# A change to a kernel

A Trainium2 kernel in raw Bass. Each change is traced through the code before it is run; then its result is given, and at the end why.

## The inputs

From the reference program:

~~~python
kernel_name = 'mk_decoder_postln_d2_seqx_r8_577a51'
~~~

The reference program's inputs, by name, type and shape:

~~~text
x: float32 [8, 256, 128]
ctx_1024: float32 [8, 512, 128]
L0_attn_ln_att_g: float32 [128]
L0_attn_ln_att_b: float32 [128]
L0_attn_ln_ffn_g: float32 [128]
L0_attn_ln_ffn_b: float32 [128]
L0_attn_att_time_decay: float32 [128]
L0_attn_att_time_first: float32 [128]
L0_attn_att_mix_k: float32 [128]
L0_attn_att_mix_v: float32 [128]
L0_attn_att_mix_r: float32 [128]
L0_attn_att_wk: float32 [128, 128]
L0_attn_att_wv: float32 [128, 128]
L0_attn_att_wr: float32 [128, 128]
L0_attn_att_wo: float32 [128, 128]
L0_attn_ffn_mix_k: float32 [128]
L0_attn_ffn_mix_r: float32 [128]
L0_attn_ffn_wk: float32 [128, 512]
L0_attn_ffn_wv: float32 [512, 128]
L0_attn_ffn_wr: float32 [128, 128]
L0_xattn_q_w: float32 [128, 128]
L0_xattn_k_w: float32 [128, 128]
L0_xattn_norm_w: float32 [128]
L0_xattn_gate_w: float32 [128, 128]
L0_xattn_gate_b: float32 [128]
L0_ffn_Wr: float32 [8, 128]
L0_ffn_W1: float32 [8, 128, 512]
L0_ffn_b1: float32 [8, 512]
L0_ffn_Wo: float32 [512, 128]
L0_ffn_bo: float32 [128]
L0_ffn_gamma: float32 [128]
L0_ffn_beta: float32 [128]
L1_attn_W_attn: float32 [128, 384]
L1_attn_b_attn: float32 [384]
L1_attn_W_proj: float32 [128, 128]
L1_attn_b_proj: float32 [128]
L1_xattn_Wq: float32 [1024, 128]
L1_xattn_bq: float32 [1024]
L1_xattn_Wk: float32 [1024, 128]
L1_xattn_bk: float32 [1024]
L1_xattn_Wv: float32 [1024, 128]
L1_xattn_bv: float32 [1024]
L1_xattn_Wo: float32 [128, 1024]
L1_ffn_Wr: float32 [128, 8]
L1_ffn_br: float32 [8]
L1_ffn_W1: float32 [8, 128, 512]
L1_ffn_b1: float32 [8, 512]
L1_ffn_W2: float32 [8, 512, 128]
L1_ffn_b2: float32 [8, 128]
~~~

## The kernel

This version passes the check below. Parts that the changes do not touch are left out, as marked.

~~~python
from contextlib import ExitStack
import concourse.bass as bass
from concourse import mybir
F32 = mybir.dt.float32
BF16 = mybir.dt.bfloat16
U32 = mybir.dt.uint32
ALU = mybir.AluOpType
ACT = mybir.ActivationFunctionType
AX = mybir.AxisListType
P = 128
D = 128
BATCH, SEQ, CTX = 8, 256, 512
GROUP = 2
# ... lines 14 to 16 left out
QT = SEQ // P
KT = CTX // P
CT = GROUP * KT
LIN = 512
HT = LIN // P
# ... lines 22 to 27 left out
SP_ORDER = (0, 1, 3, 2)
# ... lines 29 to 40 left out
R_B2 = R_B1 + E * HT
# ... lines 42 to 60 left out
):
    with ExitStack() as stack:
# ... lines 63 to 68 left out
        fwv = sb("fwv", [P, HT, D])
# ... lines 70 to 78 left out
        wo0 = sb("wo0", [P, HT, D])
# ... lines 80 to 84 left out
        w2b = sb("w2b", [P, E, HT, D])
# ... lines 86 to 96 left out
        ident = sb("ident", [P, P])
        ident_bf = sb("ident_bf", [P, P], BF16)
        causal = sb("causal", [P, P], BF16)
        before = sb("before", [P, P], BF16)
# ... lines 101 to 153 left out
        big = sb("big", [P, HT, TOK])
        big2 = sb("big2", [P, HT, TOK])
# ... lines 156 to 164 left out
        nmax = sb("nmax", [P, 8])
        rsum = sb("rsum", [P, 2, 8])
        rinv = sb("rinv", [P, 8])
        cross_inv = sb("cross_inv", [P, 2, 8])
        lg = sb("lg", [P, TT, E])
        top = sb("top", [P, TT, E])
        topi = sb("topi", [P, TT, E], U32)
        topf = sb("topf", [P, TT, 2])
        onehot = sb("onehot", [P, TT, PARTS * E])
        ohT = sb("ohT", [PARTS * E, TOK], BF16)
        XE = big2[:, 0:2, :]
        qT, kT = sb("qT", [P, TOK]), sb("kT", [P, TOK])
        V = sb("V", [P, TT, D])
        SP_ = [sparse_c(2 * QUAD, P) for _ in range(2)]
        spT = [sparse_c(2 * TOK) for _ in range(3)]
        km_both = sparse_c(2 * QUAD * P)
        km = [km_both[:, i * QUAD * P:(i + 1) * QUAD * P] for i in range(2)]
        sp_turned = [spT[0], spT[1], spT[2], spT[0], spT[1], km_both, spT[2], spT[0]]
        def by_half(view):
            return view.rearrange("p (w h q) -> p w h q", w=2, h=2 * QUAD)
        s_nmax = sb("s_nmax", [P, TT, NH])
        far_nmax = sb("far_nmax", [P, GROUP, NH])
        O = sb("O", [P, TT, D])
        OT = sb("OT", [P, TOK])
        ctx_rest = ctx[:, KT:CT, :].rearrange("p k d -> p (k d)")
        XTg = ctx_rest[:, 0:GROUP * P].rearrange("p (b h c) -> p b h c", b=GROUP, c=CB)
        Vg = ctx_rest[:, 0:GROUP * P].rearrange("p (b d) -> p b d", b=GROUP)
        Vgb = ctx_rest[:, GROUP * P:2 * GROUP * P].rearrange("p (b h d) -> p b h d", b=GROUP, d=HD)
        far_scores = o_max[:, :, P + 1:2 * P + 1]
        far_keys, G, GT = (v[:, :, 1:P + 1] for v in (o_max, p_num, q_den))
        VQ = (X1[:, :, :], Y[:, :, :], O[:, :, :], OT[:, :].rearrange("p (t d) -> p t d", t=TT))
        cprob, cprobT = cross_c(4, CTX), cross_c(4, CTX)
        QTs = cross_c(2, TOK)
        CTs = cross_c(2, TOK)
        kv_more = sb("kv_more", [P, HT, TOK])
        def by_tile(view):
            return view.rearrange("p (k d) -> p k d", d=P)
        def as_row(view):
            return view[:, :, :].rearrange("p t d -> p (t d)")
        kv_arena = [(cross_c(CTX), cross_c(CTX), cross_c(CTX), cross_c(CTX)) for _ in range(2)]
        KV_HOMES = {
            0: (as_row(X0), qpT[:, :], as_row(nTok), as_row(alpha)),
            1: tuple(big2[:, i, :] for i in range(HT)),
            2: (as_row(rf), qT[:, :], kT[:, :], as_row(V)),
            3: (nT[:, :], OT[:, :], ctx[:, 0:KT, :].rearrange("p k d -> p (k d)"),
                ctx[:, KT:CT, :].rearrange("p k d -> p (k d)")),
            4: tuple(big[:, i, :] for i in range(HT)),
            5: kv_arena[1],
            6: tuple(kv_more[:, i, :] for i in range(HT)),
            7: kv_arena[0],
        }
        def keys_of(j, seq):
            return KV_HOMES[j][seq]
        def values_of(j, seq):
            return by_tile(KV_HOMES[j][GROUP + seq])
        ex1 = sb("ex1", [P, TT, E])
        esum = sb("esum", [P, TT])
        einv = sb("einv", [P, TT])
        A = sb("A", [P, TT, E])
        A_bf = sb("A_bf", [P, TT, E], BF16)
        posA = sb("posA", [P, TT, E])
        disp = mix_c(TT, SLOTS)
        comb = mix_c(TT, SLOTS)
        combT = mix_c(SB, TOK)
        xb = mix_c(GROUP, SLOTS)
        hid = mix_c(2, HT, GROUP * CAP)
        yT = mix_c(GROUP, SLOTS)
        ySl = mix_c(GROUP, SB, D)
        def by_seq(view):
            return view.rearrange("p (b s) -> p b s", b=GROUP)
        def flat(view):
            return view[:, :, :].rearrange("p t d -> p (t d)")
        zk, zv, zr = by_seq(qT[:, :]), by_seq(kT[:, :]), by_seq(qpT[:, :])
        dT, kS, vS = by_seq(flat(O)), by_seq(nT[:, :]), by_seq(flat(V))
        rS, o_new, rec = by_seq(OT[:, :]), by_seq(flat(nTok)), by_seq(flat(alpha))
        ex = [by_seq(big[:, i, :]) for i in range(4)]
        b2v, bv_, t_num, t_den = (by_seq(big2[:, i, :]) for i in range(4))
# ... lines 242 to 247 stand in the diff
            return ps[:, i, :].rearrange("p (b s) -> p b s", b=GROUP)
        psf = ps[:, :, :].rearrange("p b n -> p (b n)")
        rows_loaded, mix_loaded = semaphore("rows_loaded"), semaphore("mix_loaded")
        rec_loaded, weights_loaded = semaphore("rec_loaded"), semaphore("weights_loaded")
        ident_ready, half_turned, half_ready = (semaphore(n) for n in ("ident_ready", "half_turned", "half_ready"))
        half_key_ps, half_key_ready = semaphore("half_key_ps"), semaphore("half_key_ready")
        den_ready = semaphore("den_ready")
        layers_loaded = semaphore("layers_loaded")
        b1_loaded, b1_split, b1_placed = semaphore("b1_loaded"), semaphore("b1_split"), semaphore("b1_placed")
        consts_ready = semaphore("consts_ready")
        wT_ps = semaphore("wT_ps")
        wT_sb = semaphore("wT_sb")
        cols_ready = semaphore("cols_ready")
        x_loaded, ctx_loaded, out_stored = (semaphore(n) for n in ("x_loaded", "ctx_loaded", "out_stored"))
        RNS, LNS = 3, 6
        rvar_ready, rrstd_ready = semaphore("rvar_ready"), semaphore("rrstd_ready")
        var_ready, rstd_ready = semaphore("var_ready"), semaphore("rstd_ready")
        p_ready, tnum_ready = semaphore("p_ready"), semaphore("tnum_ready")
        xhat_ready, hT_ps, hT_ready = semaphore("xhat_ready"), semaphore("hT_ps"), semaphore("hT_ready")
        mix_ready, kvr_ps, kvr_ready = semaphore("mix_ready"), semaphore("kvr_ps"), semaphore("kvr_ready")
        wkv_arg, wkv_exp, change_ready = semaphore("wkv_arg"), semaphore("wkv_exp"), semaphore("change_ready")
        o_max_ready, o_new_ready = semaphore("o_max_ready"), semaphore("o_new_ready")
        vr_mix_ready = semaphore("vr_mix_ready")
        b2v_ready, bv_ready, wkv_ready = semaphore("b2v_ready"), semaphore("bv_ready"), semaphore("wkv_ready")
        att_ps = semaphore("att_ps")
        kf_ps, kf_relu, kf_ready = semaphore("kf_ps"), semaphore("kf_relu"), semaphore("kf_ready")
        rf_ps, rf_ready, ffn_ps = semaphore("rf_ps"), semaphore("rf_ready"), semaphore("ffn_ps")
        LAYERS = 5
        layer_done, out_ready = semaphore("layer_done"), semaphore("out_ready")
        xT_ps, xT_ready = semaphore("xT_ps"), semaphore("xT_ready")
        ctxT_ps, ctxT_ready = semaphore("ctxT_ps"), semaphore("ctxT_ready")
        ssq_ready, rms_ready, nhat_ready = semaphore("ssq_ready"), semaphore("rms_ready"), semaphore("nhat_ready")
        xw_ready = semaphore("xw_ready")
        ntok_ready, nT_ps, nT_ready = semaphore("ntok_ready"), semaphore("nT_ps"), semaphore("nT_ready")
        gate_ps, gate_sum, alpha_ready = semaphore("gate_ps"), semaphore("gate_sum"), semaphore("alpha_ready")
        qp_ps, qp_ready = semaphore("qp_ps"), semaphore("qp_ready")
        lg_ps, lg_max, lg_exp = semaphore("lg_ps"), semaphore("lg_max"), semaphore("lg_exp")
        pT_ps, pT_ready, av_ps = semaphore("pT_ps"), semaphore("pT_ready"), semaphore("av_ps")
        pT_last = semaphore("pT_last")
        route_ps, onehot_ready = semaphore("route_ps"), semaphore("onehot_ready")
        ohT_ps, ohT_ready = semaphore("ohT_ps"), semaphore("ohT_ready")
        pick_ps, xe_ready = semaphore("pick_ps"), semaphore("xe_ready")
        pre_ps, inter_ready, moe_ps = semaphore("pre_ps"), semaphore("inter_ready"), semaphore("moe_ps")
        qkv_ps, qk_ready, v_ready = semaphore("qkv_ps"), semaphore("qk_ready"), semaphore("v_ready")
        km_first, km_ready = semaphore("km_first"), semaphore("km_ready")
        far_keys_ready, far_ps, far_ready = (semaphore(n) for n in ("far_keys_ready", "far_ps", "far_ready"))
        s_ps, s_arg, s_exp = (semaphore(n) for n in ("s_ps", "s_arg", "s_exp"))
        sT_ps, sT_ready = semaphore("sT_ps"), semaphore("sT_ready")
        xg_ready, g_arg, g_exp = (semaphore(n) for n in ("xg_ready", "g_arg", "g_exp"))
        gT_ps, gT_ready = semaphore("gT_ps"), semaphore("gT_ready")
        vq_ready, so_ps, base_ready = semaphore("vq_ready"), semaphore("so_ps"), semaphore("base_ready")
        oT_ready, proj_ps = semaphore("oT_ready"), semaphore("proj_ps")
        NS = 2 * TT
        q_ps, k_ps, vx_ps = semaphore("q_ps"), semaphore("k_ps"), semaphore("vx_ps")
        q_ready, k_ready = semaphore("q_ready"), semaphore("k_ready")
        vx_ready = semaphore("vx_ready")
        c_ps, c_max, c_exp = (semaphore(n) for n in ("c_ps", "c_max", "c_exp"))
        cT_ps, cT_even, cT_odd = semaphore("cT_ps"), semaphore("cT_even"), semaphore("cT_odd")
        o_ps, context_ready = semaphore("o_ps"), semaphore("context_ready")
        wo_ps, wo_added = semaphore("wo_ps"), semaphore("wo_added")
        r1_ps, e1_arg, e1_exp = semaphore("r1_ps"), semaphore("e1_arg"), semaphore("e1_exp")
        two_hot, pos_ps, disp_ready = semaphore("two_hot"), semaphore("pos_ps"), semaphore("disp_ready")
        comb_ready, combT_ps, combT_ready = semaphore("comb_ready"), semaphore("combT_ps"), semaphore("combT_ready")
        xb_ps, xb_ready = semaphore("xb_ps"), semaphore("xb_ready")
        hid_ps, hid_ready = semaphore("hid_ps"), semaphore("hid_ready")
        y_ps, y_ready = semaphore("y_ps"), semaphore("y_ready")
        ysl_ps, ysl_ready, comb_ps = semaphore("ysl_ps"), semaphore("ysl_ready"), semaphore("comb_ps")
        def one_row(v):
            return v.rearrange("(a n) -> a n", a=1)
        def half(w, n):
            return w.rearrange("(t p) n -> p t n", p=P)
        loads = [
            (qw[:, :], q_w), (kw[:, :], k_w), (gw_raw[:, :], gate_w), (wr0_raw[:, :], m0_wr),
            (xw_raw[:, 0, :, :], half(x1_wq, D)), (xw_raw[:, 1, :, :], half(x1_wk, D)),
            (xw_raw[:, 2, :, :], half(x1_wv, D)),
            (xw_raw[:, 3, :, :], x1_wo.rearrange("p (j f) -> p j f", f=P)),
        ]
# ... lines 325 to 336 left out
        rec_loads = [
# ... lines 338 to 340 left out
            (col_rows[R_B1:R_B1 + E * HT, :], m1_b1.rearrange("e (h p) -> (e h) p", p=P)),
# ... lines 342 to 406 left out
        def _(pe):
            def keep_awake(b, count):
                for _ in range(count):
                    pe.transpose(ps[:, b, 2 * P:3 * P], ident[:, :], ident[:, :])
            def turn_seq(src, b, seq):
                for t in range(seq * QT, (seq + 1) * QT):
                    last = pe.transpose(ps[:, b, t * P:(t + 1) * P], src[:, t, :], ident[:, :])
# ... lines 414 to 434 left out
            def set_up(n):
# ... lines 436 to 438 left out
                if n < N_TURNS:
                    for g, src in enumerate(weight_turns[n][0]):
                        k = src.shape[0]
                        last = pe.transpose(ps[:, b, g * P:g * P + k], src, ident[0:k, 0:k])
# ... lines 443 to 457 left out
            def turn_ctx(n, b):
                pe.wait_ge(ctx_loaded, n * 16 + 16)
                for g in range(2):
                    for i in range(4):
                        last = pe.transpose(ps[:, b + g, i * P:(i + 1) * P], ctx[:, 4 * g + i, :], ident[:, :])
# ... lines 463 to 478 left out
            def rec_widen(n, h):
                if h == 0:
                    pe.wait_ge(mix_ready, n * 3 + 2)
                if h == 3:
                    pe.wait_ge(kf_relu, n * HT + 1)
                pe.matmul(bank((6, 7, 5, 6)[h]), fwk[:, h * P:(h + 1) * P], zk[:, :, :], start=True, stop=True)\
                    .then_inc(kf_ps, 1)
            def rec_gate(n):
                pe.wait_ge(mix_ready, n * 3 + 3)
                pe.wait_ge(kf_relu, n * HT + 2)
                token_major(7, zr[:, :, :].rearrange("p b s -> p (b s)"), fwr[:, :]).then_inc(rf_ps, 1)
            def rec_narrow(n, seq):
                pe.wait_ge(kf_ready, n * HT + HT)
                for t in range(seq * QT, (seq + 1) * QT):
                    for h in range(HT):
                        last = pe.matmul(ps[:, 5 + seq, t * D:(t + 1) * D], big2[:, h, t * P:(t + 1) * P],
                                         fwv[:, h, :], start=(h == 0), stop=(h == HT - 1))
# ... lines 496 to 514 left out
            def first_recurrent(n):
# ... lines 516 to 538 left out
                for h in range(HT):
# ... lines 540 to 545 left out
            def memory(it):
# ... lines 547 to 572 left out
                def turn_probs(t):
# ... lines 574 to 577 left out
                    for k in range(KT + t % QT + 1):
                        last = pe.transpose(psf[:, lo + k * P:lo + (k + 1) * P],
                                            prob[:, t % 2, k * P:(k + 1) * P], ident[:, :])
                    last.then_inc(pT_ps, 1)
                def values(t):
                    b, tq = t // QT, t % QT
                    if t == 0:
                        values_read(it, 6, 1)
# ... lines 586 to 590 left out
                    else:
                        pe.wait_ge(pT_last, it + 1)
                    n = KT + tq + 1
                    for k in range(n):
                        v = ctx[:, b * KT + k, :] if k < KT else nTok[:, b * QT + k - KT, :]
                        last = pe.matmul(ps[:, 6 + b, t * D:(t + 1) * D], probT[:, t // (TT - 1), k * P:(k + 1) * P], v,
                                         start=(k == 0), stop=(k == n - 1))
                    return last
                context_logits(0)
                pe.wait_ge(nT_ready, it + 1)
                own_logits(0)
                context_logits(1)
                own_logits(1)
                turned_x_read(it, 1)
                values_read(it, 6, 0)
                token_major(7, XT, gwT[:, :]).then_inc(gate_ps, 1)
                project_v(6, 6, 1)
                for t in range(TT):
                    if t < TT - 1:
                        turn_probs(t)
                    if t + 2 < TT:
                        context_logits(t + 2)
                        own_logits(t + 2)
                    if t == TT - 2:
                        turn_probs(TT - 1)
                    last = values(t)
                    if t % QT == QT - 1:
                        last.then_inc(av_ps, 1)
                project_k(7, 2, 0)
                project_k(7, 3, 1)
                project_v(7, 4, 0)
                project_v(7, 5, 1)
                project_k(0, 1, 0)
            def mixture_top1(it):
                turn_x(it, 2)
                keys_read(it, 7, 0)
                project_k(0, 2, 1)
                turned_x_read(it, 2, 0)
                keys_read(it, 0, 0)
                for t in range(TT):
                    if t == QT:
                        turned_x_read(it, 2, 1)
                    last = pe.matmul(ps[:, 1, t * E:(t + 1) * E], XT[:, t * P:(t + 1) * P], wr0T[:, :],
                                     start=True, stop=True)
                last.then_inc(route_ps, 1)
                values_read(it, 7, 1)
                project_v(0, 5, 0)
                project_v(0, 6, 1)
                project_k(2, 7, 0)
                keys_read(it, 0, 1)
                pe.wait_ge(onehot_ready, it + 1)
                for t in range(TT):
                    last = pe.transpose(ps[0:PARTS * E, 2, t * P:(t + 1) * P], onehot[:, t, :], ident[:, :])
                last.then_inc(ohT_ps, 1)
                def pick_rows(e):
                    pe.matmul(bank(3 + e % 2), pick[:, e, :], ohT[0:E, :], start=True, stop=True)\
                        .then_inc(pick_ps, 1)
                acc = (5, 6, 7, 0)
                pe.wait_ge(layers_loaded, 16 * len(layer_loads))
                project_k(3, 4, 0)
                pe.wait_ge(ohT_ready, it + 1)
                pick_rows(0)
                keys_read(it, 3, 0)
                pick_rows(1)
                for e in range(E):
                    pe.wait_ge(xe_ready, it * E + e + 1)
                    if e == 0:
                        values_read(it, 0, 1)
                    for h in range(HT):
                        last = pe.matmul(bank(acc[h]), w1a[:, e, h * P:(h + 1) * P], XE[:, e % 2, :],
                                         start=(e == 0), stop=(e == E - 1))
                        if e == E - 1:
                            last.then_inc(pre_ps, 1)
                    h = e - 2
                    if 0 <= h < HT:
                        if h == 0:
                            pe.wait_ge(b1_placed, 32)
# ... lines 668 to 677 stand in the diff
                project_k(1, 3, 0)
                project_k(1, 4, 1)
                project_v(1, 5, 0)
                project_v(1, 6, 1)
                project_k(4, 7, 0)
                keys_read(it, 1, 0)
                project_k(4, 3, 1)
                keys_read(it, 1, 1)
                project_v(4, 4, 0)
                values_read(it, 1, 0)
                project_v(4, 5, 1)
            def project_q(it, j, b):
                pe.matmul(bank(b), xwT[:, 0, j, :], XT[:, :], start=True, stop=True).then_inc(q_ps, 1)
            def project_k(j, b, seq):
                pe.matmul(bank(b), xwT[:, 1, j, :], ctxT[:, seq * CTX:(seq + 1) * CTX], start=True, stop=True)\
                    .then_inc(k_ps, 1)
            def project_v(j, b, seq):
                for k in range(KT):
                    c = seq * KT + k
                    last = pe.matmul(ps[:, b, k * P:(k + 1) * P], ctxT[:, c * P:(c + 1) * P], xwT[:, 2, j, :],
                                     start=True, stop=True)
                last.then_inc(vx_ps, 1)
            def keys_read(it, j, seq):
                pe.wait_ge(k_ready, it * (2 * PAIRS) + K_ORDER.index((j, seq)) + 1)
            def values_read(it, j, seq):
                pe.wait_ge(vx_ready, it * (2 * PAIRS) + V_ORDER.index((j, seq)) + 1)
            def sparse_attention(it):
                turn_x(it, 3)
# ... lines 706 to 717 stand in the diff
                                     start=True, stop=True)
                last.then_inc(qkv_ps, 1)
                token_major(7, XT, wattn[:, 2 * D:3 * D]).then_inc(qkv_ps, 1)
                def far_scores_of():
                    pe.wait_ge(far_keys_ready, it + 1)
                    for b in range(GROUP):
                        t = b * QT + 1
                        last = pe.matmul(ps[:, 4, b * P:(b + 1) * P], qT[:, t * P:(t + 1) * P], far_keys[:, b, :],
                                         start=True, stop=True)
                    last.then_inc(far_ps, 1)
                def mask_scores(u):
                    if u >= 2:
                        pe.wait_ge(s_arg, it * UNITS + u - 1)
                    for s in (2 * (u % 2), 2 * (u % 2) + 1):
                        pe.matmul(bank(s), ident_bf[:, :], causal[:, :].unsqueeze(1).to_broadcast([P, QUAD, P]),
                                  start=True, stop=False)
                def scores(u):
                    n = u // 2
                    t = SP_ORDER[n]
                    if n == 0:
                        pe.wait_ge(km_first, it + 1)
                    else:
                        pe.wait_ge(km_ready, it * (TT - 1) + n)
                    for s in (2 * (u % 2), 2 * (u % 2) + 1):
                        r = slice(s * SW, (s + 1) * SW)
                        last = pe.matmul(bank(s), qT[r, t * P:(t + 1) * P],
                                         km[n % 2][r, :], start=False, stop=True)
                    last.then_inc(s_ps, 1)
                def turn_probs(u):
                    pe.wait_ge(s_exp, it * UNITS + u + 1)
                    if u:
                        pe.wait_ge(sT_ready, it * UNITS + u)
                    else:
                        pe.wait_ge(far_ready, it + 1)
                    for i in range(2 * QUAD):
                        for w in range(2):
                            r = slice(w * DK, (w + 1) * DK)
                            last = pe.transpose(ps[:, 4 + w, i * DK:(i + 1) * DK], SP_[u % 2][r, i, :], ident[r, r])
                    last.then_inc(sT_ps, 1)
                def turn_far(n):
# ... lines 758 to 764 stand in the diff
                    else:
                        pe.wait_ge(v_ready, it + 1)
                def values(n, parts=(0, P)):
                    t = SP_ORDER[n]
                    b, far, o = t // QT, t % QT == 1, 6 + n % 2
                    pe.wait_ge(sT_ready, it * UNITS + 2 * n + 2)
# ... lines 771 to 778 stand in the diff
                                r = slice(s * SW, (s + 1) * SW)
                                moving = by_half(sp_turned[2 * n + s // 2])[:, :, (s % 2) * QUAD + i, :]
# ... lines 781 to 786 stand in the diff
                    if P in parts:
                        last.then_inc(so_ps, 1)
                def project(seq):
                    pe.wait_ge(oT_ready, it * TT + (seq + 1) * QT)
                    if seq == 0:
                        pe.wait_ge(s_arg, it * UNITS + UNITS - 1)
                    token_major_seq(1 + seq, qT, wproj[:, :], seq).then_inc(proj_ps, 1)
                pe.wait_ge(qk_ready, it * 2 + 2)
                def masked_scores(u):
                    mask_scores(u)
                    scores(u)
                masked_scores(0)
                masked_scores(1)
                far_scores_of()
                masked_scores(2)
                keep_awake(5, 5)
                turn_probs(0)
                masked_scores(3)
                turn_probs(1)
                masked_scores(4)
                values(0)
                turn_probs(2)
                masked_scores(5)
                turn_probs(3)
                turn_far(1)
                masked_scores(6)
                turn_probs(4)
                masked_scores(7)
                turn_probs(5)
                values(1)
                turn_probs(6)
                turn_far(2)
                values(2, (0,))
                turn_probs(7)
                values(2, (P,))
                project(0)
                values(3)
                pe.wait_ge(s_arg, it * UNITS + UNITS)
                project_v(2, 3, 1)
                project(1)
                project_k(2, 4, 1)
                project_k(3, 5, 1)
                project_v(2, 7, 0)
            def cross_attention(it, more_groups=True):
                turn_x(it, 4)
                def scores(j, t):
                    if t == 0:
                        pe.wait_ge(q_ready, it * PAIRS + j + 1)
                    for h in range(2):
                        r = slice(h * DK, (h + 1) * DK)
                        pe.matmul(bank(2 * (t % 2) + h), QTs[r, j % 2, t * P:(t + 1) * P], keys_of(j, t // QT)[r, :],
                                  start=True, stop=True).then_inc(c_ps, 1)
                def turn_probs(j, t):
                    for h in range(2):
                        pe.wait_ge(c_exp, it * (NS * PAIRS) + j * NS + 2 * t + h + 1)
                        if h == 0:
                            if t == 0 and j >= 2:
                                pe.wait_ge(wo_added, it * (PAIRS - 1) + j - 1)
                            if t or j:
                                pe.wait_ge(cT_even, it * (TT * PAIRS) + j * TT + t)
                                pe.wait_ge(cT_odd, it * (TT * PAIRS) + j * TT + t)
                            else:
                                keys_read(it, 3, 1)
                        for k in range(KT):
                            for u in range(2):
                                r = slice(u * DK, (u + 1) * DK)
                                o = (h * KT + k) * DK
                                last = pe.transpose(ps[:, 4 + u, o:o + DK], cprob[r, 2 * (t % 2) + h, k * P:(k + 1) * P],
                                                    ident[r, r])
                        last.then_inc(cT_ps, 1)
                def turned_read(j, n):
                    for copied in (cT_even, cT_odd):
                        pe.wait_ge(copied, it * (TT * PAIRS) + j * TT + n)
                def values(j, seq):
                    if seq:
                        pe.wait_ge(context_ready, it * (PAIRS * GROUP) + j * GROUP + 1)
                    elif j:
                        pe.wait_ge(context_ready, it * (PAIRS * GROUP) + j * GROUP)
# ... lines 865 to 910 left out
                values_read(it, 2, 0)
# ... lines 912 to 919 left out
                values_read(it, 3, 1)
# ... lines 921 to 934 left out
            def mixture_top2(it, more=True):
# ... lines 936 to 971 left out
                def turn_comb():
# ... lines 973 to 975 left out
                    for k in range(SB):
                        for t in range(TT):
                            n = min(P, SLOTS - k * P)
                            last = pe.transpose(ps[0:n, 5 + k, t * P:(t + 1) * P], comb[:, t, k * P:k * P + n],
                                                ident[:, :])
# ... lines 981 to 983 left out
                def up(e):
                    for h in range(HT):
# ... lines 986 to 988 left out
                def down(e):
# ... lines 990 to 992 left out
                    for h in range(HT):
                        last = pe.matmul(ps[:, 2 + e % 2, 0:W], w2b[:, e, h, :], hid[:, e % 2, h, :],
                                         start=(h == 0), stop=(h == HT - 1))
                    last.then_inc(y_ps, 1)
                if more:
                    values_read(it + 1, 5, 1)
                up(0)
                for e in range(E):
# ... lines 1001 to 1010 left out
                    if more and 3 <= e < 3 + HT // 2:
# ... lines 1012 to 1022 left out
                for b in range(GROUP):
                    for k in range(SB):
                        n = min(P, SLOTS - k * P)
                        last = pe.transpose(ps[0:n, b, k * D:(k + 1) * D], yT[:, b, k * P:k * P + n], ident[:, :])
# ... lines 1027 to 1050 left out
        def _(act):
            def copy(dst, src):
                return act.activation(dst, src, ACT.Copy)
            def set_up(n):
# ... lines 1055 to 1062 left out
                copy(dst, src).then_inc(wT_sb, 1)
# ... lines 1064 to 1068 left out
            def x_turned(it, n):
                for seq in range(GROUP):
                    act.wait_ge(xT_ps, (it * LAYERS + n - 1) * GROUP + seq + 1)
                    r = slice(seq * SEQ, (seq + 1) * SEQ)
                    copy(XT[:, r], ps[:, XT_BANKS[n - 1][seq], r]).then_inc(xT_ready, 1)
            def ctx_turned(n, b):
                for g in range(2):
                    act.wait_ge(ctxT_ps, n * 2 + g + 1)
                    copy(ctxT[:, g * 512:(g + 1) * 512], bank(b + g)).then_inc(ctxT_ready, 1)
# ... lines 1078 to 1081 left out
            def rec_projected(n, i, b):
                act.wait_ge(kvr_ps, n * 3 + i + 1)
                copy((kS, vS)[i][:, :, :], seqs(b)).then_inc(kvr_ready, 1)
# ... lines 1085 to 1094 left out
            def rec_rectify(n, h):
                act.wait_ge(kf_ps, n * HT + h + 1)
# ... lines 1097 to 1105 left out
            def first_key(seq):
                return copy(kS[:, seq, :], ps[:, 6 + seq, seq * SEQ:(seq + 1) * SEQ])
            def first_recurrent(n):
# ... lines 1109 to 1121 left out
                copy(xbv_wide, cols[:, R_XBV:R_XBV + PAIRS].unsqueeze(2).to_broadcast([P, PAIRS, P])).then_inc(cols_ready, 1)
# ... lines 1123 to 1129 left out
                for h in range(HT):
# ... lines 1131 to 1133 left out
            def keys(it, j, b, seq):
                act.wait_ge(k_ps, it * (2 * PAIRS) + K_ORDER.index((j, seq)) + 1)
                act.activation(keys_of(j, seq), bank(b), ACT.Identity, bias=col(R_BK + j)).then_inc(k_ready, 1)
            def context_values(it, j, b, seq):
                act.wait_ge(vx_ps, it * (2 * PAIRS) + V_ORDER.index((j, seq)) + 1)
                copy(values_of(j, seq), tiles(b)).then_inc(vx_ready, 1)
            def memory(it):
# ... lines 1141 to 1146 left out
                    last.then_inc(ssq_ready, 1)
                act.wait_ge(xT_ps, it * (LAYERS * GROUP) + GROUP)
                act.activation(OT[:, :], bank(0), ACT.Identity, scale=col(R_NORMW)).then_inc(xw_ready, 1)
                keys(it, 6, 1, 0)
                copy(XT[:, :], bank(0)).then_inc(xT_ready, GROUP)
                act.wait_ge(qp_ps, it + 1)
                copy(qpT[:, :], bank(3)).then_inc(qp_ready, 1)
                act.wait_ge(nT_ps, it + 1)
                act.activation(nT[:, :], bank(1), ACT.Identity, scale=col(R_NORMW)).then_inc(nT_ready, 1)
                keys(it, 6, 5, 1)
                context_values(it, 6, 7, 0)
                def exps(t):
                    n = CTX + (t % QT + 1) * P
                    act.wait_ge(lg_max, it * TT + t + 1)
                    lo = 2 * (t % 2) * 512
                    act.activation(prob[:, t % 2, 0:n], psf[:, lo:lo + n], ACT.Exp, bias=nmax[:, t:t + 1],
                                   scale=lg_scale[:, t:t + 1], accum_out=rsum[:, 0, t:t + 1]).then_inc(lg_exp, 1)
                exps(0)
                context_values(it, 6, 6, 1)
                exps(1)
                for t in range(TT - 1):
                    n = CTX + (t % QT + 1) * P
                    act.wait_ge(pT_ps, it * TT + t + 1)
                    copy(probT[:, 0, 0:n], psf[:, 4 * 512:4 * 512 + n]).then_inc(pT_ready, 1)
                    if t + 2 < TT:
                        exps(t + 2)
                    if t == QT:
                        act.wait_ge(gate_sum, it + 1)
                        act.activation(alpha[:, :, :], alpha[:, :, :], ACT.Sigmoid).then_inc(alpha_ready, 1)
                keys(it, 7, 2, 0)
                keys(it, 7, 3, 1)
                context_values(it, 7, 4, 0)
                context_values(it, 7, 5, 1)
                keys(it, 0, 1, 0)
            def mixture_top1(it):
                x_turned(it, 2)
                keys(it, 0, 2, 1)
                context_values(it, 0, 5, 0)
                context_values(it, 0, 6, 1)
                keys(it, 2, 7, 0)
                act.wait_ge(ohT_ps, it + 1)
                copy(ohT[:, :], ps[0:PARTS * E, 2, :]).then_inc(ohT_ready, 1)
                keys(it, 3, 4, 0)
                for h, b in enumerate((5, 6, 7, 0)):
                    act.wait_ge(pre_ps, it * HT + h + 1)
                    act.activation(big[:, h, :], bank(b), ACT.Gelu).then_inc(inter_ready, 1)
                keys(it, 1, 3, 0)
                keys(it, 1, 4, 1)
                context_values(it, 1, 5, 0)
                context_values(it, 1, 6, 1)
                keys(it, 4, 7, 0)
                keys(it, 4, 3, 1)
                context_values(it, 4, 4, 0)
                context_values(it, 4, 5, 1)
            def sparse_attention(it):
                act.wait_ge(cols_ready, 6)
                x_turned(it, 3)
                context_values(it, 3, 6, 0)
                act.wait_ge(qkv_ps, it * 4 + 1)
                act.activation(qT[:, :], bank(1), ACT.Identity, bias=battq_scaled[:, 0:1], scale=float(HD) ** -0.5)\
                    .then_inc(qk_ready, 1)
                act.wait_ge(qkv_ps, it * 4 + 2)
                act.activation(kT[:, :], bank(2), ACT.Identity, bias=col(R_BATT + 1)).then_inc(qk_ready, 1)
                def exps(u):
                    act.wait_ge(s_arg, it * UNITS + u + 1)
                    act.activation(SP_[u % 2], SP_[u % 2], ACT.Exp).then_inc(s_exp, 1)
                def turned(u):
                    act.wait_ge(sT_ps, it * UNITS + u + 1)
                    if u in (3, 4):
                        act.wait_ge(so_ps, it * TT + 1)
                    if u == 5:
                        act.wait_ge(s_ps, it * UNITS + UNITS)
                    if u in (6, 7):
                        act.wait_ge(so_ps, it * TT + 2)
                    copy(sp_turned[u], ps[:, 4:6, :].rearrange("p b n -> p (b n)")).then_inc(sT_ready, 1)
                def far_exps(b):
                    act.wait_ge(g_arg, it * GROUP + b + 1)
# ... lines 1224 to 1230 stand in the diff
                turned(0)
                exps(1)
                turned(1)
                exps(2)
                exps(3)
                far_exps(0)
                turned(2)
                exps(4)
                turned(3)
                far_turned(0)
                exps(5)
                far_exps(1)
                turned(4)
                turned(5)
                exps(6)
                exps(7)
                turned(6)
                far_turned(1)
                turned(7)
                context_values(it, 2, 3, 1)
            def cross_attention(it, more_groups=True):
                def queries(j):
                    act.wait_ge(q_ps, it * PAIRS + j + 1)
                    act.activation(QTs[:, j % 2, :], bank(7), ACT.Identity, bias=bq_scaled[:, j:j + 1],
                                   scale=float(DK) ** -0.5).then_inc(q_ready, 1)
                def exps(j, t, h):
                    s = 2 * t + h
                    act.wait_ge(c_max, it * (NS * PAIRS) + j * NS + s + 1)
                    act.activation(cprob[:, 2 * (t % 2) + h, :], bank(2 * (t % 2) + h), ACT.Exp, bias=nmax[:, s:s + 1],
                                   accum_out=rsum[:, j % 2, s:s + 1]).then_inc(c_exp, 1)
                def keep_context(j, seq):
                    act.wait_ge(o_ps, it * (PAIRS * GROUP) + j * GROUP + seq + 1)
                    r = slice(seq * SEQ, (seq + 1) * SEQ)
                    copy(CTs[:, j % 2, r], ps[:, 6, r]).then_inc(context_ready, 1)
                def pair(j):
                    for t in range(TT):
                        nj, nt = (j, t + 1) if t + 1 < TT else (j + 1, 0)
                        if t % 2 == 0:
                            for h in range(2):
                                exps(nj, nt, h)
                        act.wait_ge(cT_ps, it * (NS * PAIRS) + j * NS + 2 * t + 2)
                        copy(cprobT[:, 2 * (t % 2) + 1, :], bank(5)).then_inc(cT_odd, 1)
                        if t == 0 and j:
                            keep_context(j - 1, 1)
                        if t == 1 and j == 0:
                            queries(1)
                        if t % 2 and nj < PAIRS:
                            for h in range(2):
                                exps(nj, nt, h)
                        if t == 2:
                            keep_context(j, 0)
                        if t == 3 and j + 2 < PAIRS:
                            queries(j + 2)
                        if t == 2 and j == 2 and more_groups:
                            rec_turned(it + 1, 1, 7, R_LNG, R_LNB)
                        if t == 2 and j in (3, 4) and more_groups:
                            rec_projected(it + 1, j - 3, 7)
                        if t in (1, 2) and j in (5, 6) and more_groups:
                            rec_exp(it + 1, 2 * (j - 5) + t - 1)
                keys(it, 2, 4, 1)
                keys(it, 3, 5, 1)
                context_values(it, 2, 7, 0)
                x_turned(it, 4)
                queries(0)
                context_values(it, 3, 6, 1)
                exps(0, 0, 0)
                exps(0, 0, 1)
                for j in range(PAIRS):
                    pair(j)
                keep_context(PAIRS - 1, 1)
            def mixture_top2(it, more=True):
                x_turned(it, 5)
                if more:
                    rec_receptance(it + 1, 7)
                    ctx_turned(it + 1, 5)
                act.wait_ge(e1_arg, it + 1)
                act.activation(ex1[:, :, :], ex1[:, :, :], ACT.Exp).then_inc(e1_exp, 1)
# ... lines 1308 to 1312 left out
                for b in range(GROUP):
                    act.wait_ge(xb_ps, it * GROUP + b + 1)
                    copy(xb[:, b, :], ps[:, 3 + b, 0:SLOTS]).then_inc(xb_ready, 1)
                W = GROUP * CAP
                def comb_turned():
                    act.wait_ge(combT_ps, it + 1)
                    for k in range(SB):
                        n = min(P, SLOTS - k * P)
                        last = copy(combT[0:n, k, :], ps[0:n, 5 + k, :])
                    last.then_inc(combT_ready, 1)
                def relu(e):
                    act.wait_ge(hid_ps, it * E + e + 1)
                    for h in range(HT):
                        last = act.activation(hid[:, e % 2, h, :], ps[:, e % 2, h * W:(h + 1) * W], ACT.Relu,
                                              bias=col(R_B1 + e * HT + h))
                    last.then_inc(hid_ready, 1)
                relu(0)
                for e in range(E):
# ... lines 1331 to 1340 left out
                    if more and 3 <= e < 3 + HT // 2:
# ... lines 1342 to 1345 left out
                for b in range(GROUP):
                    act.wait_ge(ysl_ps, it * GROUP + b + 1)
                    for k in range(SB):
                        n = min(P, SLOTS - k * P)
                        last = copy(ySl[0:n, b, k, :], ps[0:n, b, k * D:(k + 1) * D])
# ... lines 1351 to 1362 left out
        def _(pool):
# ... lines 1364 to 1366 left out
            pool.memset(ident[:, :], 0.0)
# ... lines 1368 to 1371 left out
            select(ident[:, :], ALU.not_equal, 1.0, 0, [[-1, P]], 1)
# ... lines 1373 to 1383 left out
            def masks():
# ... lines 1385 to 1389 left out
                for dst, src in ((ident_bf, ident), (causal, causal_f), (before, before_f), (iota_e, iota_ei),
# ... lines 1391 to 1467 left out
            def group(it, more=True):
# ... lines 1469 to 1486 left out
                def keys_of_tile(n):
                    t = SP_ORDER[n]
# ... lines 1489 to 1544 left out
        def _(dve):
# ... lines 1546 to 1643 left out
            def rec_feed(n, last_use_of_x=None):
                for h in range(HT):
                    dve.wait_ge(kf_relu, n * HT + h + 1)
# ... lines 1647 to 1793 left out
            def sparse_attention(it):
                def unit(u):
                    n, w = u // 2, u % 2
                    t = SP_ORDER[n]
# ... lines 1798 to 1809 left out
                def far(n):
                    b = SP_ORDER[n] // QT
                    by_key = "p (h c) -> p h c"
                    dve.tensor_tensor(G[:, b, :].rearrange(by_key, c=CB), far_scores[:, b, :].rearrange(by_key, c=CB),
                                      s_nmax[:, n, :].unsqueeze(2).to_broadcast([P, NH, CB]), ALU.add).then_inc(g_arg, 1)
                def divided(n):
                    t, o = SP_ORDER[n], 6 + n % 2
# ... lines 1817 to 1835 left out
                t = SP_ORDER[0]
# ... lines 1837 to 1845 left out
                for u in range(UNITS):
# ... lines 1847 to 1854 left out
                    if u % 2 and SP_ORDER[u // 2] % QT == 1:
                        far(u // 2)
# ... lines 1857 to 2045 left out
~~~

## The check

Each version is built for the chip and then run in the instruction-level simulator with its race detector on. The run must end, and the outputs must be finite and agree with the reference within bounds. A version can fail by a data race, a semaphore race, a deadlock, NaN or inf, wrong values, a read of memory that it has not written, or a refusal by the build. The simulator fills memory that was never written with NaN and refuses most reads of bytes that still belong to an earlier tile.

## Change 1, to the kernel above

~~~diff
--- before.py
+++ after.py
@@ -242,6 +242,8 @@
         ps = stack.enter_context(nc.psum_tensor("ps", [P, 8, 512], F32))
         def bank(i):
             return ps[:, i, :]
+        def far_turn(n):
+            return ps[:, 7, 2 * P:3 * P] if n == 1 else ps[:, 0, 0:P]
         def tiles(i):
             return ps[:, i, :].rearrange("p (t d) -> p t d", t=TT)
         def seqs(i):
@@ -668,10 +670,12 @@
                         pe.matmul(bank(acc[h]), b1_parts[:, h * P:(h + 1) * P], ohT[:, :], start=False, stop=False)
                     if e + 2 < E:
                         pick_rows(e + 2)
-                pe.wait_ge(inter_ready, it * HT + HT)
+                pe.wait_ge(inter_ready, it * HT + HT - 1)
                 for t in range(TT):
                     o = ps[:, 1 + t // QT, t * D:(t + 1) * D]
                     for h in range(HT):
+                        if t == 0 and h == HT - 1:
+                            pe.wait_ge(inter_ready, it * HT + HT)
                         last = pe.matmul(o, big[:, h, t * P:(t + 1) * P], wo0[:, h, :], start=(h == 0), stop=(h == HT - 1))
                     if t % QT == QT - 1:
                         last.then_inc(moe_ps, 1)
@@ -706,12 +710,12 @@
                 values_read(it, 1, 1)
                 project_v(3, 6, 0)
                 keys_read(it, 4, 1)
-                values_read(it, 3, 0)
                 turned_x_read(it, 3, 0)
                 pe.matmul(ps[:, 1, 0:SEQ], wattn[:, 0:D], XT[:, 0:SEQ], start=True, stop=True)
                 turned_x_read(it, 3, 1)
                 pe.matmul(ps[:, 1, SEQ:TOK], wattn[:, 0:D], XT[:, SEQ:TOK], start=True, stop=True).then_inc(qkv_ps, 1)
                 pe.matmul(bank(2), wattn[:, D:2 * D], XT[:, :], start=True, stop=True).then_inc(qkv_ps, 1)
+                values_read(it, 3, 0)
                 pe.wait_ge(xg_ready, it + 1)
                 for b in range(GROUP):
                     last = pe.matmul(ps[:, 6, b * D:(b + 1) * D], XTg[:, b, :, :], wattn[:, 2 * D:3 * D],
@@ -758,7 +762,7 @@
                     b = SP_ORDER[n] // QT
                     pe.wait_ge(g_exp, it * GROUP + b + 1)
                     values_bank_read(n)
-                    pe.transpose(ps[:, 6 + n % 2, 2 * P:3 * P], G[:, b, :], ident[:, :]).then_inc(gT_ps, 1)
+                    pe.transpose(far_turn(n), G[:, b, :], ident[:, :]).then_inc(gT_ps, 1)
                 def values_bank_read(n):
                     if n >= 2:
                         pe.wait_ge(oT_ready, it * TT + n - 1)
@@ -771,8 +775,6 @@
                     if n == 0:
                         pe.wait_ge(vq_ready, it + 1)
                     values_bank_read(n)
-                    if far:
-                        pe.wait_ge(gT_ready, it * GROUP + b + 1)
                     for c in parts:
                         for i in range(QUAD):
                             for s in range(STRIPS):
@@ -781,6 +783,8 @@
                                 last = pe.matmul(ps[r, o, c:c + P], quad_ones[:, i, :] if c else VQ[i][:, t, r], moving,
                                                  start=(i == 0), stop=(i == QUAD - 1 and not far))
                         if far:
+                            if c == 0:
+                                pe.wait_ge(gT_ready, it * GROUP + b + 1)
                             last = pe.matmul(ps[:, o, c:c + P],
                                              head_ones[:, :, :].rearrange("p h c -> p (h c)") if c else Vg[:, b, :],
                                              GT[:, b, :], start=False, stop=True)
@@ -1224,7 +1228,7 @@
                     act.activation(G[:, b, :], G[:, b, :], ACT.Exp).then_inc(g_exp, 1)
                 def far_turned(b):
                     act.wait_ge(gT_ps, it * GROUP + b + 1)
-                    copy(GT[:, b, :], ps[:, 6 + SP_ORDER.index(b * QT + 1) % 2, 2 * P:3 * P]).then_inc(gT_ready, 1)
+                    copy(GT[:, b, :], far_turn(SP_ORDER.index(b * QT + 1))).then_inc(gT_ready, 1)
                 act.wait_ge(far_ps, it + 1)
                 copy(far_scores, ps[:, 4, 0:GROUP * P].rearrange("p (b n) -> p b n", b=GROUP)).then_inc(far_ready, 1)
                 exps(0)
~~~

### Trace

1. The hunks, in order.
 - `far_turn(n)` is new: bank 7 cols 256:384 for n == 1, otherwise bank 0 cols 0:128.
 - `mixture_top1`: the wait on `inter_ready` drops from 4 to 3 per iteration. The full wait moves to t == 0, h == 3. Buffers: `big`, banks 1 and 2.
 - `sparse_attention` on PE: `values_read(it, 3, 0)` moves behind the q and k products (banks 1 and 2), still ahead of the bank 6 product.
 - `turn_far` writes `far_turn(n)`.
 - `values` loses its early `gT_ready` wait and regains it under `if far`, `c == 0`.
 - ACT `far_turned` reads `far_turn(...)`.

2. Do writer and reader of `far_turn` agree? `SP_ORDER` is (0, 1, 3, 2), so the far tiles (odd t) are n = 1 (t = 1, b = 0) and n = 2 (t = 3, b = 1). PE calls `turn_far(1)` and `turn_far(2)`. ACT computes `SP_ORDER.index(1)` = 1 and `SP_ORDER.index(3)` = 2. So b = 0 uses bank 7 as before, and b = 1 moves from bank 6 to bank 0 on both sides. The view is [128, 128] F32 in one bank: a legal PE output and ACT input. The function sits in the scope enclosing both engine bodies.

3. Is bank 0 free when `turn_far(2)` writes it? Even units use banks 0 and 1, odd units 2 and 3. The last user of bank 0 is unit 6, through `masked_scores(6)`. PE then runs `masked_scores(7)` on banks 2 and 3, and later `turn_probs(6)`, which waits `s_exp >= it*8 + 7`. That increment comes from `exps(6)`, which waits `s_arg >= it*8 + 7`, the DVE signal for unit 6. `mask_scores(u)` already takes `s_arg` as the release of a unit's banks. The body of DVE `unit` is left out, but the use of `s_arg` as release is printed. `turn_far(2)` follows `turn_probs(6)` on PE, so the DVE read is finished.

4. Who writes bank 0 after that, while ACT may be reading it? `values(2, (0,))` writes bank 6 and, before its far product, waits `gT_ready >= it*2 + 2`, the increment of `far_turned(1)`. Every later PE instruction stands behind that wait, among them `project` on banks 1 and 2, the projections on 3, 4, 5 and 7, and cross `scores(0, 0)` on bank 0. DVE's unit 7 reads banks 2 and 3. No engine meets the copy in bank 0.

5. Does moving the `gT_ready` wait expose a bank collision for n = 1? `values(1)` writes bank 7 with its strip products, and `far_turned(0)` reads bank 7. The Trainium skill's PSUM page says a TensorE write and a ScalarE read on one bank and quadrant collide even at different columns, so this decides the hunk. Only the far product now waits for the copy directly.
 ACT order is `turned(3)`, `far_turned(0)`, `exps(5)`, `far_exps(1)`, `turned(4)`. The wait in `values(1)` itself is `sT_ready >= it*8 + 4`, only `turned(3)`, which would not cover it. But `turn_probs(5)` precedes `values(1)` on PE and waits `s_exp >= it*8 + 6` and `sT_ready >= it*8 + 5`. These come from `exps(5)` and `turned(4)`, both behind `far_turned(0)`. The Trainium skill calls ScalarE's queue strict FIFO, so the copy out of bank 7 has ended. The collision is excluded.

6. The same question for n = 2: its strips write bank 6 while `far_turned(1)` may still read. That copy now reads bank 0, so the old bank 6 sharing is gone. The wait in `values_bank_read(2)`, `oT_ready >= it*4 + 1`, still guards bank 6 against the DVE read of `values(0)`.
 `values(2, (P,))` has no `gT_ready` wait, but PE met it in the (0,) part. n = 0 and n = 3 are not far. `GT[:, b, :]` is therefore written before every far product.

7. Accumulation: each c part completes strips plus far product before the next c's start in that bank. The far product still uses `start=False` on columns the strips wrote. The transpose into bank 0 clears bits only there, and unit 6's group there was already stopped.

8. Can a cycle form? PE at the far part of `values(2, (0,))` needs `far_turned(1)`, which stands behind ACT `exps(7)` and `turned(6)`. Those need `s_arg` 8, `sT_ps` 7 and `so_ps` 2: `masked_scores(7)`, `turn_probs(6)` and `values(1)`, all earlier on PE. For n = 1, `far_turned(0)` needs `turn_far(1)`, also earlier, and `turned(3)` with `so_ps` 1 from `values(0)`. No cycle.

9. `mixture_top1`: at t = 0, h = 0, 1, 2 read `big[:, 0..2]`, and ACT increments `inter_ready` in h order, so 3 covers them. At h = 3 the wait for 4 precedes the read. t = 1 to 3 follow. In the interval the fourth Gelu reads bank 0 and writes `big[:, 3]`, while PE writes bank 1. Bank 1's routing scores precede `onehot_ready`, which PE already awaited. Different bytes and different banks.

10. The moved `values_read(it, 3, 0)`: bank 6, read by `context_values(it, 3, 6, 0)`, is next written by the `XTg` product, still behind the wait. Bank 7's product and banks 4 and 5 come later still.
 Did the old place order something else? ACT runs `x_turned(it, 3)` for both sequences before that copy, so the old wait also finished sequence 1's copy before bank 1 was written. Now only `turned_x_read(it, 3, 0)` precedes the first half product in bank 1. If sequence 1 were turned in bank 1, that would collide.
 `XT_BANKS` is left out, so this cannot be closed by number. The printed split waits place the second half behind `turned_x_read(it, 3, 1)`, and bank 2 is written after that too. Nothing printed puts sequence 1 in bank 1.
 XT's columns themselves are covered: 0:256 by the first wait, 256:512 by the second.

11. Weighing: the riskiest new access is the bank 7 strip writing of `values(1)` without its own wait, closed by `turn_probs(5)` waiting on `exps(5)` and `turned(4)`. The bank 0 transpose is closed by `s_exp` for unit 6. The remaining doubt is a bank conflict through the unseen `XT_BANKS`. The forecast is that the version passes.

Verdict before the run: it passes the check (chance of passing: 84 in 100).

### Result

The version passed the check. It also gave the right result on a Trainium2 chip.

## Why change 1 passed

A near version failed with a data race:

~~~text
PsumBankConflict: PSUM bank conflict (core 0): Activation READ(ps) and the earlier PE WRITE(ps) both use PSUM bank 6, partitions 0-31, and nothing orders them: the earlier instruction is PE instruction #617 and engine Activation is only synchronized with PE instructions through #608.
Prior Instruction I-900 :  PE Matmult out=[dt.float32@ps_set+3072:[[4096, 32], [1, 128]]] in=[dt.float32@arena_set+3200:[[10240, 128], [512, 2], [1, 64]], dt.float32@O_set+384:[[512, 128], [1, 32]]] start_tensor_calc=False stop_tensor_calc=False tile_size=(128, 32) tile_position=(0, 0) 
[cut]
~~~

From that version to this one:

~~~diff
--- before.py
+++ after.py
@@ -243,4 +243,6 @@
         def bank(i):
             return ps[:, i, :]
+        def far_turn(n):
+            return ps[:, 7, 2 * P:3 * P] if n == 1 else ps[:, 0, 0:P]
         def tiles(i):
             return ps[:, i, :].rearrange("p (t d) -> p t d", t=TT)
@@ -761,5 +763,5 @@
                     pe.wait_ge(g_exp, it * GROUP + b + 1)
                     values_bank_read(n)
-                    pe.transpose(ps[:, 6 + n % 2, 2 * P:3 * P], G[:, b, :], ident[:, :]).then_inc(gT_ps, 1)
+                    pe.transpose(far_turn(n), G[:, b, :], ident[:, :]).then_inc(gT_ps, 1)
                 def values_bank_read(n):
                     if n >= 2:
@@ -1227,5 +1229,5 @@
                 def far_turned(b):
                     act.wait_ge(gT_ps, it * GROUP + b + 1)
-                    copy(GT[:, b, :], ps[:, 6 + SP_ORDER.index(b * QT + 1) % 2, 2 * P:3 * P]).then_inc(gT_ready, 1)
+                    copy(GT[:, b, :], far_turn(SP_ORDER.index(b * QT + 1))).then_inc(gT_ready, 1)
                 act.wait_ge(far_ps, it + 1)
                 copy(far_scores, ps[:, 4, 0:GROUP * P].rearrange("p (b n) -> p b n", b=GROUP)).then_inc(far_ready, 1)
~~~

The place most likely to break is the turned far block of n = 2. Once the `gT_ready` wait sits under `if far` and `c == 0`, the strip products of `values(2, (0,))` write bank 6 with no wait on `far_turned(1)`. In the near version that copy still read `ps[:, 6 + SP_ORDER.index(b * QT + 1) % 2, 2 * P:3 * P]`, bank 6 for b = 1. The message names an Activation read and an earlier PE matmul write in bank 6, partitions 0-31. The write's `[[4096, 32], [1, 128]]` output with `O_set+384` as an operand fits a strip product with i = 2 and t = 3, which is n = 2. The only lines that differ move the turned block of n = 2 out of bank 6, so the read is `far_turned(1)`.

The line that holds here is `return ps[:, 7, 2 * P:3 * P] if n == 1 else ps[:, 0, 0:P]`, used by both the transpose and the copy: n = 2 goes to bank 0. Bank 0 is free because `turn_probs(6)`, just before `turn_far(2)`, waits for unit 6's `s_exp`.

For n = 1 bank 7 stays shared, but `turn_probs(5)` precedes `values(1)` and waits for `s_exp` from `exps(5)` and `sT_ready` from `turned(4)`, both behind `far_turned(0)` on ACT. The deciding rule is in the message and the Trainium skill's PSUM page: two engines must be ordered per bank and quadrant, whatever the columns.

The trace in hindsight. The forecast was right. Steps 5 and 6 decided it: n = 1 in bank 7 is covered by `turn_probs(5)`, and the bank 6 sharing of n = 2 is gone. Step 3 supplied the release of bank 0. Step 10 rested on the left-out `XT_BANKS`; the pass settles, for the simulator, its doubt about sequence 1 being turned in bank 1. Step 3 leaned on the left-out DVE `unit` body, and the pass bears out that reading too. The chip run gave the right result; it alone does not prove the ordering.

To carry over. When a wait is moved behind some matmuls, check which PSUM bank and quadrant those matmuls write against the bank the awaited copy reads, and for each tile where they share one, find an earlier wait on the same engine that already covers the copy, or move the turned block to another bank.
